# Final merge walk: six rotating PSUM windows with two alternating spare banks, bank opens and closes overlapped with the matmuls, and an earlier LayerNorm shift step in the last hop

A Trainium2 kernel in raw Bass, reviewed for correctness before it was run.

## The reference

~~~python
import numpy as np
import jax
import jax.numpy as jnp
def _softmax(x, axis=-1):
    return jax.nn.softmax(x, axis=axis)
def _gelu(x):
    return jax.nn.gelu(x, approximate=True)
def _silu(x):
    return jax.nn.silu(x)
def _sigmoid(x):
    return jax.nn.sigmoid(x)
def _layernorm(x, axis=-1, eps=1e-05):
    m = jnp.mean(x, axis=axis, keepdims=True)
    v = jnp.var(x, axis=axis, keepdims=True)
    return (x - m) / jnp.sqrt(v + eps)
def _scatter_add(tgt, idx, src, axis=0):
    return tgt.at[idx].add(src)
def _segment_sum(src, seg, n):
    return jax.ops.segment_sum(src, seg, n)
kernel_name = 'mk_gnn_resnorm_d2_gnn_r64_d3580a'
def setup_inputs(seed: int=0):
    np.random.seed(seed)
    _w = jnp.asarray
    def _rec_inputs():
        import jax
        import jax.numpy as jnp
        _gk = jax.random.key(seed)
        x = -0.000202 + 1 * jax.random.normal(jax.random.fold_in(_gk, 1), (50000, 128), jnp.float32)
        src = jax.random.randint(jax.random.fold_in(_gk, 2), (25000,), 0, 50000, jnp.int32)
        dst = jax.random.randint(jax.random.fold_in(_gk, 3), (25000,), 0, 50000, jnp.int32)
        _o = jnp.argsort(dst, stable=True)
        src = src[_o]
        dst = dst[_o]
        edge_attr3_4x1 = jax.random.uniform(jax.random.fold_in(_gk, 12), (25000, 4, 1), jnp.float32, 0.0, 1)
        edge_attr_70 = 0.000111316 + 1.00009 * jax.random.normal(jax.random.fold_in(_gk, 13), (25000, 70), jnp.float32)
        return (x, src, dst, edge_attr3_4x1, edge_attr_70)
    x, src, dst, edge_attr3_4x1, edge_attr_70 = _rec_inputs()
    def _L0_gnn_setup():
        import jax, jax.numpy as jnp
        import numpy as np
        N_NODES = 50000
        IN_C = 128
        OUT_C = 128
        EDGE_F = 65
        N_EDGES = 12500
        EDGE_ATTR_COLS = 70
        key = jax.random.key(seed)
        ks = jax.random.split(key, 10)
        fcat = 3 * IN_C + EDGE_F
        sc = lambda d: 1.0 / np.sqrt(d)
        return {'x': jax.random.normal(ks[0], (N_NODES, IN_C), dtype=jnp.float32), 'edge_index': jax.random.randint(ks[1], (2, N_EDGES), 0, N_NODES, dtype=jnp.int32), 'edge_attr': jax.random.normal(ks[2], (N_EDGES, EDGE_ATTR_COLS), dtype=jnp.float32), 'Wf': jax.random.normal(ks[3], (fcat, IN_C), dtype=jnp.float32) * sc(fcat), 'bf': jnp.zeros((IN_C,), dtype=jnp.float32), 'Wq': jax.random.normal(ks[4], (IN_C, IN_C), dtype=jnp.float32) * sc(IN_C), 'Wk': jax.random.normal(ks[5], (IN_C, IN_C), dtype=jnp.float32) * sc(IN_C), 'Wa': jax.random.normal(ks[6], (IN_C, 1), dtype=jnp.float32) * sc(IN_C), 'Wu': jax.random.normal(ks[7], (IN_C, OUT_C), dtype=jnp.float32) * sc(IN_C), 'bu': jnp.zeros((OUT_C,), dtype=jnp.float32)}
    _L0_gnn_all = _L0_gnn_setup()
    _L0_gnn_in = {k: v for k, v in _L0_gnn_all.items() if k in ('Wf', 'bf', 'Wq', 'Wk', 'Wa', 'Wu', 'bu')}
    del _L0_gnn_all
    def _L1_gnn_setup():
        import jax, jax.numpy as jnp
        import numpy as np
        N_NODES = 50000
        N_EDGES = 12500
        N_HEADS = 4
        FEAT = 128
        key = jax.random.key(seed)
        k1, k2, k3, k4 = jax.random.split(key, 4)
        h = jax.random.normal(k1, (N_NODES, FEAT), dtype=jnp.float32)
        e = jax.random.uniform(k2, (N_EDGES, N_HEADS, 1), dtype=jnp.float32)
        src = jax.random.randint(k3, (N_EDGES,), 0, N_NODES, dtype=jnp.int64)
        dst = jax.random.randint(k4, (N_EDGES,), 0, N_NODES, dtype=jnp.int64)
        return {'h': h, 'e': e, 'src': src, 'dst': dst}
    _L1_gnn_all = _L1_gnn_setup()
    _L1_gnn_in = {k: v for k, v in _L1_gnn_all.items() if k in ()}
    del _L1_gnn_all
    return {'x': x, 'src': src, 'dst': dst, 'edge_attr3_4x1': edge_attr3_4x1, 'edge_attr_70': edge_attr_70, 'L0_gnn_Wf': _L0_gnn_in['Wf'], 'L0_gnn_bf': _L0_gnn_in['bf'], 'L0_gnn_Wq': _L0_gnn_in['Wq'], 'L0_gnn_Wk': _L0_gnn_in['Wk'], 'L0_gnn_Wa': _L0_gnn_in['Wa'], 'L0_gnn_Wu': _L0_gnn_in['Wu'], 'L0_gnn_bu': _L0_gnn_in['bu']}
def reference(x, src, dst, edge_attr3_4x1, edge_attr_70, L0_gnn_Wf, L0_gnn_bf, L0_gnn_Wq, L0_gnn_Wk, L0_gnn_Wa, L0_gnn_Wu, L0_gnn_bu):
    import jax
    import jax.numpy as jnp
    def _L0_gnn_ref(x, edge_index, edge_attr, Wf, bf, Wq, Wk, Wa, Wu, bu):
        import jax, jax.numpy as jnp
        import numpy as np
        N_NODES = 50000
        IN_C = 128
        OUT_C = 128
        EDGE_F = 65
        N_EDGES = 12500
        EDGE_ATTR_COLS = 70
        src = edge_index[0]
        tgt = edge_index[1]
        ni = x[src]
        nj = x[tgt]
        mask = (edge_attr[:, 0:1] < 8).astype(x.dtype)
        fcat = jnp.concatenate([ni, nj, ni - nj, edge_attr[:, :EDGE_F]], axis=1)
        f = jax.nn.elu(fcat @ Wf + bf) * mask
        scale = IN_C ** (-0.5)
        q = ni @ Wq
        k = f @ Wk
        a = jnp.tanh(q * k * scale @ Wa)
        numerator = jnp.exp(a)
        a_sum = jax.ops.segment_sum(a, src, num_segments=N_NODES)
        denominator = jnp.exp(a_sum)[src]
        s = numerator / denominator
        z = s * f
        aggr = jax.ops.segment_sum(z, src, num_segments=N_NODES)
        return (x + aggr) @ Wu + bu
    def _L1_gnn_ref(h, e, src, dst):
        import jax, jax.numpy as jnp
        import numpy as np
        N_NODES = 50000
        N_EDGES = 12500
        N_HEADS = 4
        FEAT = 128
        N = h.shape[0]
        H = e.shape[-2]
        x = h.reshape(N, H, -1)
        src2 = jnp.concatenate([src, dst])
        dst2 = jnp.concatenate([dst, src])
        e2 = jnp.concatenate([e, e], axis=0)
        e_sum = jax.ops.segment_sum(e2, dst2, num_segments=N)
        e2 = e2 / e_sum[dst2]
        gamma = 0.0
        loop = jnp.arange(N, dtype=src.dtype)
        src3 = jnp.concatenate([src2, loop])
        dst3 = jnp.concatenate([dst2, loop])
        e3 = jnp.concatenate([e2, jnp.full((N, H, 1), gamma, dtype=e.dtype)], axis=0)
        e3 = jnp.where((src3 == dst3)[:, None, None], gamma, e3)
        def f(y):
            return jax.ops.segment_sum(y[src3] * e3, dst3, num_segments=N)
        dt = jnp.asarray(1.0, dtype=h.dtype)
        k1 = f(x)
        k2 = f(x + dt * k1 / 3)
        k3 = f(x + dt * (k2 - k1 / 3))
        k4 = f(x + dt * (k1 - k2 + k3))
        y = x + dt * 0.125 * (k1 + 3 * (k2 + k3) + k4)
        return y.reshape(N, -1)
    edge_index = jnp.stack([src, dst])
    x = _layernorm(x + _L0_gnn_ref(x, edge_index, edge_attr_70, L0_gnn_Wf, L0_gnn_bf, L0_gnn_Wq, L0_gnn_Wk, L0_gnn_Wa, L0_gnn_Wu, L0_gnn_bu), axis=-1)
    x = _layernorm(x + _L1_gnn_ref(x, edge_attr3_4x1, src, dst), axis=-1)
    return x
_drawn_inputs = setup_inputs
def setup_inputs(seed=0):
    import zlib
    import numpy as np
    out = dict(_drawn_inputs(seed))
    spreads = {'L0_gnn_bf': (0.0, 0.1), 'L0_gnn_bu': (0.0, 0.1)}
    factors = {'L0_gnn_Wq': 3.77, 'L0_gnn_Wk': 3.805, 'L0_gnn_Wa': 3.708}
    for name, (base, spread) in spreads.items():
        noise = np.random.default_rng([zlib.crc32(name.encode()), seed]).standard_normal(out[name].shape)
        drawn = base * np.exp(spread * noise) if base else spread * noise
        out[name] = jnp.asarray(drawn.astype(out[name].dtype))
    for name, factor in factors.items():
        out[name] = (out[name] * factor).astype(out[name].dtype)
    return out
~~~

## The kernel before

This version passed the check below.

Parts that the change does not touch are left out, as marked.

~~~python
from contextlib import ExitStack
import struct
import concourse.bass as bass
from concourse import mybir
F32 = mybir.dt.float32
I32 = mybir.dt.int32
ALU = mybir.AluOpType
ACT = mybir.ActivationFunctionType
N = 50000
E = 25000
D = 128
H = 4
HF = D // H
EF = 65
AF = 70
EPS = 1e-5
Q = 4
ST = Q * 128
NS = -(-E // ST)
LASTP = (E - (NS - 1) * ST) // Q
LP0 = LASTP // 16 * 16
assert LASTP * Q == E - (NS - 1) * ST
W = 264
FZ, FA, FE, FX = 1, 129, 130, 134
FAR = W - 1
NPT = 6
C = 392
M = 128 * C
B = 8
NB = C // B
SN = 512
EP, EC = 125, 200
MID = (N - 1) / 2
BIAS = 255.5
PAD_ID = 2 * E
PAD = struct.unpack("f", struct.pack("I", int(N - MID + BIAS) << 16 | PAD_ID))[0]
FAR_OFF = float(1 << 20)
FLIPS = {k: 2 if k == 9 else 1 for k in range(1, 17)}
EARLY = [(k, j) for k in range(1, 10) for j in range(k - 1, -1, -1)]
PER_STEP = 9
TURN0 = len(EARLY) // PER_STEP
TURNS = 14
SORT_STEPS = TURN0 + TURNS
AHEAD = 3
DECODE = SORT_STEPS - AHEAD
SORT2 = DECODE + 3
SPREAD = SORT2 + SORT_STEPS
LATE = SPREAD + 2
FAR_STEPS = 8
DR = 3
DC = N // 128 // DR
DMAIN = DC * DR * 128
DREST = N - DMAIN
DSLOTS = 44
BF16 = mybir.dt.bfloat16
BLOCKS = M // 128
FOLD, FB = 98, BLOCKS // 98
STEPS = 792
GROUP = 12
GROUPS = STEPS // GROUP
CHUNK = 21 * GROUP
CHUNKS = -(-STEPS // CHUNK)
WIN3 = 131
SLOT = 512
WIDE = 3 * (D + 1)
SCRATCH = 7 * SLOT
SPARE = 400
WORDS = 24
FIELD = 13
RING = 8
OHS = 4
TRI_OF = GROUP // 3
DNS = 6
def sort_before(k):
    return 1 + sum(FLIPS[i] + 2 * i + (2 if i >= 10 else 0) for i in range(1, k))
SORTED = sort_before(17)
def sort_at(k):
    return k * (k - 1) // 2 % 2
# ... lines 79 to 84 left out
def build(nc, x, src, dst, e_in, Wf, bf, Wa, Wu, bu, x_t, ea_t, ea_0, wqk_in, out):
    rows_e = nc.dram_tensor("rows_e", (2 * E + 8, W), F32).ap()
    pairs = rows_e[0:2 * E, :].rearrange("(e r) w -> e (r w)", r=2)
    sorted_d = nc.dram_tensor("sorted_d", (128 * SN,), F32).ap()
    far_d = nc.dram_tensor("far_d", (128 * SN,), F32).ap()
    x1s = nc.dram_tensor("x1s", (M, D), F32).ap()
    da_d = nc.dram_tensor("da_d", (M, D + 1), F32).ap()
    res_d = nc.dram_tensor("res_d", (M, D), F32).ap()
    u = [nc.dram_tensor(f"u{i}", (M, D), F32).ap() for i in range(3)]
    dn_d = nc.dram_tensor("dn_d", (N, D), F32).ap()
    fin_d = nc.dram_tensor("fin_d", (M, D + 1), F32).ap()
    key_d = nc.dram_tensor("key_d", (M,), F32).ap()
    rel_d = nc.dram_tensor("rel_d", (128, STEPS), F32).ap()
    place_d = nc.dram_tensor("place_d", (STEPS // WORDS, 32), I32).ap()
    total = [nc.dram_tensor(f"total{i}", (M, D), F32).ap() for i in range(2)]
    with ExitStack() as ctx:
        def sb(name, shape, dt=F32, stage=None):
            return (stage or ctx).enter_context(nc.sbuf_tensor(name, shape, dt))
        def sem(name):
            return ctx.enter_context(nc.semaphore(name))
        psum = ctx.enter_context(nc.psum_tensor("psum", [128, 4096], F32))
# ... lines 106 to 208 left out
        with nc.Block(no_gpsimd_drain=True) as block:
            @block.sync
            def _(sp):
# ... lines 212 to 243 left out
                for s in range(NS):
# ... lines 245 to 273 left out
                    if 0 <= k < LATE // FAR_STEPS:
                        for n in range(NPT):
                            last = (k + 1) * FAR_STEPS - 1
                            sp.wait_ge(put_out[(last - n) % NPT], ((last - n) // NPT + 1) * 16)
                        e0, hw = k * FAR_STEPS * ST, SN // 2
                        two = far_pair[:, :].rearrange("p (c w) -> p c w", w=2)
# ... lines 280 to 287 left out
            def _(g):
                g.iota(pos_i[:, :], [[1, SN]], base=0, channel_multiplier=0).then_inc(iota_done, 1)
                g.iota(part_i[:, :], [[0, 1]], base=0, channel_multiplier=1).then_inc(iota_done, 1)
                g.iota(id_i[:, :, :], [[1, 2], [2, EC]], base=0, channel_multiplier=2 * EC).then_inc(iota_done, 1)
                for s in range(NS):
                    i = s % NPT
                    if s == 0:
                        g.wait_ge(idx_a, 32)
                    if s == 2:
                        g.iota(row_i[:, :], [[1, C]], base=0, channel_multiplier=C).then_inc(iota_done, 1)
                        g.wait_ge(idx_b, 32)
                    if s == 12:
# ... lines 300 to 428 left out
            def _(v):
# ... lines 430 to 448 left out
                def encode(n, at, payload, to, P, K):
                    v.wait_ge(enc_set, at)
                    v.tensor_scalar(side_sign[0:P, 0:K], n, float(N // 2), 2.0, ALU.is_ge, ALU.mult).then_inc(enc_set, 1)
                    v.wait_ge(enc_set, at + 1)
                    v.tensor_scalar(side_sign[0:P, 0:K], side_sign[0:P, 0:K], -1.0, None, ALU.add).then_inc(enc_set, 1)
# ... lines 454 to 488 left out
                def compare(n, a, s, count):
                    v.wait_ge(srt_set[n], count)
                    lo, hi = (srt[a][:, :].rearrange("p (g t s) -> p g t s", t=2, s=s)[:, :, i, :] for i in range(2))
                    lo_out, hi_out = (srt[1 - a][:, :].rearrange("p (g t s) -> p g t s", t=2, s=s)[:, :, i, :]
                                      for i in range(2))
                    v.tensor_tensor(lo_out, lo, hi, ALU.min).then_inc(srt_set[n], 1)
                    v.tensor_tensor(hi_out, lo, hi, ALU.max).then_inc(srt_set[n], 1)
                def flip(n, k):
                    v.wait_ge(srt_set[n], sort_before(k))
# ... lines 498 to 570 left out
                def chains():
# ... lines 572 to 578 left out
                    v.wait_ge(end_set, 3)
                    v.tensor_tensor(ends_here[:, :], ends_here[:, :], tmp1[:, :], ALU.max).then_inc(end_set, 1)
                    v.wait_ge(end_set, 4)
                    v.tensor_scalar(first_b[:, :], ones[:, 0:128], ends_here[:, 0:1], first_f[:, 0:1], ALU.mult, ALU.mult
                                    ).then_inc(end_set, 1)
                def end_rows():
# ... lines 585 to 601 left out
                    for i in range(9):
                        v.wait_ge(end_set, 12 + i)
                        a, b = at[i % 2], at[1 - i % 2]
                        v.tensor_tensor(b[:, 0:C], a[:, 0:C], a[:, 2 ** i:C + 2 ** i], ALU.min).then_inc(end_set, 1)
                    v.wait_ge(end_set, 21)
                    v.tensor_copy(end_i[:, :], end_b[:, 0:C]).then_inc(enc_set, 1)
# ... lines 608 to 703 left out
        NG = 5
# ... lines 705 to 718 left out
        NP = NB + 1
# ... lines 720 to 870 left out
        def own_vector(v):
# ... lines 872 to 977 left out
            v.memset(cross_sum[:, :], 0.0)
            v.tensor_tensor(skip[:, :], not_last[:, :], is_end[:, :], ALU.max).then_inc(idx_set, 1)
            v.tensor_scalar(skip1[:, :], ends_here[:, :], -FAR_OFF, FAR_OFF, ALU.mult, ALU.add).then_inc(idx_set, 1)
            v.wait_ge(idx_set, 2)
# ... lines 982 to 1016 left out
        def d_load(sp, k):
            if 0 <= k <= DC:
                P, RR = d_shape(k)
# ... lines 1020 to 1023 left out
        def d_store(sp, k):
            if 0 <= k <= DC:
                P, RR = d_shape(k)
                sp.wait_ge(d_normed_set, k + 1)
                sp.dma_start(d_rows(dn_d, k), d_normed[k % 4][0:P, 0:RR, :]).then_inc(d_out[k % 4], 16)
        def d_tensor(pe, k):
            if k > DC:
                return
            P, RR = d_shape(k)
# ... lines 1033 to 1042 left out
        def d_scalar(act, k):
            if 3 <= k <= DC + 3:
                n = k - 3
                P, RR = d_shape(n)
# ... lines 1047 to 1052 left out
            if 4 <= k <= DC + 4:
                n = k - 4
                P, RR = d_shape(n)
# ... lines 1056 to 1062 left out
        def d_add(v, k):
            if 2 <= k <= DC + 2:
                n = k - 2
                P, RR = d_shape(n)
# ... lines 1067 to 1072 left out
        def d_statistics(v, k):
            if 2 <= k <= DC + 2:
                n = k - 2
                P, RR = d_shape(n)
# ... lines 1077 to 1080 left out
        def d_shifts(v, k):
            if 3 <= k <= DC + 3:
                n = k - 3
                P, RR = d_shape(n)
# ... lines 1085 to 1087 left out
        def d_moments(v, k):
            if 2 <= k <= DC + 2:
                n = k - 2
                P, RR = d_shape(n)
# ... lines 1092 to 1106 left out
        def o_scale(act, k):
# ... lines 1108 to 1114 left out
            t.then_inc(o_normed, 1)
        def o_shifts(v, k):
            v.wait_ge(o_rstd, k + 1)
            v.tensor_tensor(rstd[k % 3][:, :], rstd[k % 3][:, :], keep[:, k * B:(k + 1) * B], ALU.mult).then_inc(o_shift, 1)
# ... lines 1119 to 1143 left out
        walk_set, walk_mm, walk_in, walk_out = msg_w_set, masked_set, put_out[5], far_out
        base, walk_in0, walk_out0 = NS, put_count(5), 16 + LATE // FAR_STEPS * 16
        fin_f, res_f, tn_f = ([t[:, :, :].rearrange("p j f -> p (j f)") for t in a] for a in (fin, res, tn))
        BATCHES, TRIS = BLOCKS // B, STEPS // 3
        block_keys = fin_f[0][0:FOLD, 0:FB * 128].rearrange("p (g q) -> p g q", g=FB)
        last_keys, last_at = fin_f[0][0:1, 520:520 + BATCHES], fin_f[0][0:1, 580:580 + BATCHES]
        at_close = fin_f[0][0:1, 640:640 + TRIS].bitcast(I32)
        picks = fin_f[1][0:FOLD, 0:FB * CHUNK].rearrange("p (g k) -> p g k", g=FB)
        moved = fin_f[1][0:1, 0:TRIS].bitcast(I32)
        need_a, need_b = need[0:1, 0:GROUPS], need[0:1, GROUPS:2 * GROUPS]
        at_block = fin_f[2][0:1, 0:STEPS].bitcast(I32)
        block_at, win3 = res_f[0][:, 0:STEPS], res_f[0][:, STEPS + 1:STEPS + 1 + WIN3]
        rel = res_f[1][:, 0:STEPS]
        rel_t, rel_i = res_f[2][:, 0:CHUNK], res_f[2][:, CHUNK:2 * CHUNK].bitcast(I32)
        win_f = res_f[2][0:1, 2 * CHUNK:2 * CHUNK + WIN3]
        at_open = res_f[2][0:1, 640:640 + TRIS].bitcast(I32)
        window, third, place = (t[0:1, 0:STEPS].bitcast(I32) for t in tn_f)
        walk = bank[7]
        SETUP, PER = 6, 2 * FB + 6
        WALK1 = 3
        WINB = WALK1 + 3 * CHUNKS
        ROWB = WINB + 2
        OUTB = ROWB + 9
        N_WIN, N_ROW = SETUP + CHUNKS * PER, SETUP + CHUNKS * PER + FB + 13
        N_WALK = N_ROW + 31
        def chunk(x):
            return slice(x * CHUNK, min((x + 1) * CHUNK, STEPS))
        def places_sync(sp, b):
            if b == 1:
                for i in range(3):
                    sp.wait_ge(x1_out[(NP - 1 - i) % 3], times(NP - 1 - i, 3) * 16)
                sp.dma_start(key_d.rearrange("(p c) -> p c", c=C), keyf[:, :]).then_inc(walk_out, 16)
                sp.wait_ge(walk_out, walk_out0 + 16)
                sp.dma_start(block_keys, key_d.rearrange("(g r q) -> r g q", g=FB, q=128)).then_inc(walk_in, 16)
                sp.dma_start(last_keys, key_d.rearrange("(c k) -> k c", k=B * 128)[B * 128 - 1:B * 128, :],
                             allow_slow_non_contiguous=True).then_inc(walk_in, 16)
            if b == OUTB:
                sp.wait_ge(walk_set, base + N_WALK)
                sp.dma_start(rel_d[:, :], rel).then_inc(walk_out, 16)
                sp.dma_start(place_d[:, 0:WORDS].unsqueeze(0), place.rearrange("o (g k) -> o g k", k=WORDS)).then_inc(walk_out, 16)
                sp.dma_start(place_d[:, WORDS:32].unsqueeze(0), at_open.rearrange("o (g k) -> o g k", k=WORDS // 3)
                             ).then_inc(walk_out, 16)
            if b == NB:
                sp.wait_ge(walk_out, walk_out0 + 16 + 16 * 3)
        def places_tensor(pe, b):
            x, stage_of = (b - WALK1) // 3, (b - WALK1) % 3
            if 0 <= x < CHUNKS and stage_of < 2:
                n = chunk(x).stop - chunk(x).start
                if stage_of == 0:
                    pe.wait_ge(walk_set, base + SETUP + x * PER + FB + 1)
                    for g in range(FB):
                        t = pe.matmul(walk[:, 0:n], ones[0:FOLD, 0:128], picks[:, g, 0:n], start=g == 0, stop=g == FB - 1)
                else:
                    pe.wait_ge(walk_set, base + SETUP + x * PER + 2 * FB + 2)
                    for g in range(FB):
                        t = pe.matmul(walk[:, 256:256 + n], block_keys[:, g, :], picks[:, g, 0:n], start=g == 0,
                                      stop=g == FB - 1)
                t.then_inc(walk_mm, 1)
            if b == WINB:
                pe.wait_ge(walk_set, base + N_WIN + FB)
                for g in range(FB):
                    t = pe.matmul(walk[:, 0:WIN3], ones[0:FOLD, 0:128], picks[:, g, 0:WIN3], start=g == 0, stop=g == FB - 1)
                t.then_inc(walk_mm, 1)
        def places_vector(v, b):
            SHR = ALU.logical_shift_right
            def so_far(n):
                v.wait_ge(walk_set, base + n)
            def next_op(n, out, a, s1, op, s2=None, op2=None):
                so_far(n)
# ... lines 1213 to 1217 left out
            if b == WALK1 - 1:
                v.wait_ge(walk_in, walk_in0 + 32)
                v.tensor_copy(bin_i[0:FOLD, :], block_keys[:, :, 127]).then_inc(walk_set, 1)
                v.tensor_scalar(block_no[:, :], pos[:, 0:FB], float(FOLD), part[:, 0:1], ALU.mult, ALU.add).then_inc(walk_set, 1)
                v.tensor_scalar(win3, pos[:, 0:WIN3], 3.0, 2.0, ALU.mult, ALU.add).then_inc(walk_set, 1)
                next_op(3, bin_i[0:FOLD, :], bin_i[0:FOLD, :], 7, SHR)
                so_far(4)
# ... lines 1225 to 1227 left out
            if 0 <= x < CHUNKS:
# ... lines 1229 to 1235 left out
                elif stage_of == 1:
                    v.wait_ge(walk_mm, base + 2 * x + 1)
                    v.tensor_copy(block_at[:, chunk(x)], walk[:, 0:n]).then_inc(walk_set, 1)
                    so_far(at + FB + 2)
                    for g in range(FB):
                        v.tensor_scalar(picks[:, g, 0:n], block_at[0:FOLD, chunk(x)], block_no[0:FOLD, g:g + 1], None,
                                        ALU.is_equal).then_inc(walk_set, 1)
                else:
                    at += 2 * FB + 2
                    v.wait_ge(walk_mm, base + 2 * x + 2)
                    so_far(at)
                    v.scalar_tensor_tensor(rel_t[:, 0:n], block_at[:, chunk(x)], 128.0, walk[:, 256:256 + n], ALU.mult,
                                           ALU.add).then_inc(walk_set, 1)
                    so_far(at + 1)
                    v.scalar_tensor_tensor(rel_t[:, 0:n], pos[:, 0:n], -128.0, rel_t[:, 0:n], ALU.mult, ALU.add
                                           ).then_inc(walk_set, 1)
                    next_op(at + 2, rel_i[:, 0:n], rel_t[:, 0:n], -128.0 * k0, ALU.add)
                    so_far(at + 3)
                    v.tensor_copy(rel[:, chunk(x)], rel_i[:, 0:n]).then_inc(walk_set, 1)
            at = N_WIN
            if b == WINB:
                so_far(at)
                for g in range(FB):
                    v.tensor_scalar(picks[:, g, 0:WIN3], win3[0:FOLD, :], bins[0:FOLD, g:g + 1], None, ALU.is_ge
                                    ).then_inc(walk_set, 1)
            at += FB
            if b == WINB + 1:
                v.wait_ge(walk_mm, base + 2 * CHUNKS + 1)
                so_far(at)
                v.tensor_tensor(win_f, win3[0:1, :], walk[0:1, 0:WIN3], ALU.add).then_inc(walk_set, 1)
                next_op(at + 1, closing[:, :], win_f, 1.0, ALU.add)
                next_op(at + 2, closing[:, :], closing[:, :], 21846.0, ALU.mult)
                next_op(at + 3, closing[:, :], closing[:, :], 16, SHR)
                next_op(at + 4, closing[:, :], closing[:, :], float(1 + base), ALU.add)
                so_far(at + 5)
                v.memset(closing[:, WIN3 - 1:WIN3], TRIS + 1 + base).then_inc(walk_set, 1)
                v.tensor_copy(freeing[:, :], last_keys).then_inc(walk_set, 1)
                next_op(at + 7, freeing[:, :], freeing[:, :], 7, SHR)
                next_op(at + 8, last_at, pos[0:1, 0:BATCHES], float(B), ALU.mult, float(B - 1), ALU.add)
                so_far(at + 9)
                v.tensor_tensor(freeing[:, :], freeing[:, :], last_at, ALU.add).then_inc(walk_set, 1)
                next_op(at + 10, freeing[:, :], freeing[:, :], 21846.0, ALU.mult)
                next_op(at + 11, freeing[:, :], freeing[:, :], 16, SHR)
                next_op(at + 12, freeing[:, :], freeing[:, :], float(1 + base), ALU.add)
            at += 13
            by_group = [t.rearrange("o (g k) -> o g k", k=GROUP)[:, :, GROUP - 1] for t in (block_at[0:1, :], third)]
            last_of = [t.rearrange("o (g k) -> o g k", k=3)[:, :, 2] for t in (third, place)]
            if b == ROWB:
                so_far(at)
                v.tensor_copy(at_block, block_at[0:1, :]).then_inc(walk_set, 1)
                next_op(at + 1, at_block, at_block, 63, ALU.bitwise_and)
                next_op(at + 2, at_block, at_block, float(D + 1), ALU.mult)
            if b == ROWB + 1:
                so_far(at + 3)
                v.tensor_tensor(window[:, 0:SN], pos[0:1, :], block_at[0:1, 0:SN], ALU.subtract).then_inc(walk_set, 1)
                v.scalar_tensor_tensor(window[:, SN:STEPS], pos[0:1, 0:STEPS - SN], float(SN), block_at[0:1, SN:STEPS],
                                       ALU.add, ALU.subtract).then_inc(walk_set, 1)
                next_op(at + 5, window, window, float(WIN3 * 3 - 3), ALU.min)
                next_op(at + 6, third, window, 21846.0, ALU.mult)
            if b == ROWB + 2:
                next_op(at + 7, third, third, 16, SHR)
                so_far(at + 8)
                v.scalar_tensor_tensor(window, third, -3.0, window, ALU.mult, ALU.add).then_inc(walk_set, 1)
                next_op(at + 9, window, window, float(D + 1), ALU.mult)
            if b == ROWB + 3:
                next_op(at + 10, place, third, 9363.0, ALU.mult)
                next_op(at + 11, place, place, 16, SHR)
                so_far(at + 12)
                v.scalar_tensor_tensor(place, place, -7.0, third, ALU.mult, ALU.add).then_inc(walk_set, 1)
            if b == ROWB + 4:
                next_op(at + 13, place, place, float(SLOT), ALU.mult)
                so_far(at + 14)
                v.memset(moved, 0).then_inc(walk_set, 1)
                so_far(at + 15)
                v.tensor_tensor(moved[:, 1:TRIS], last_of[0][:, 1:TRIS], last_of[0][:, 0:TRIS - 1], ALU.subtract
                                ).then_inc(walk_set, 1)
                so_far(at + 16)
                v.scalar_tensor_tensor(at_open, last_of[1], -float(SCRATCH), moved, ALU.add, ALU.mult).then_inc(walk_set, 1)
                v.memset(at_close, SCRATCH + SPARE).then_inc(walk_set, 1)
                so_far(at + 18)
                v.scalar_tensor_tensor(at_close[:, 1:TRIS], last_of[1][:, 0:TRIS - 1], -float(SCRATCH), moved[:, 1:TRIS],
                                       ALU.add, ALU.mult).then_inc(walk_set, 1)
            if b == ROWB + 5:
                next_op(at + 19, at_open, at_open, float(SCRATCH + SPARE), ALU.add)
                next_op(at + 20, at_close[:, 1:TRIS], at_close[:, 1:TRIS], float(SCRATCH + SPARE), ALU.add)
                next_op(at + 21, at_open, at_open, FIELD, ALU.logical_shift_left)
                so_far(at + 22)
                v.tensor_tensor(at_open, at_open, at_close, ALU.bitwise_or).then_inc(walk_set, 1)
                so_far(at + 23)
                v.tensor_tensor(place, place, window, ALU.add).then_inc(walk_set, 1)
            if b == ROWB + 6:
                next_op(at + 24, place, place, FIELD, ALU.logical_shift_left)
                so_far(at + 25)
                v.tensor_tensor(place, place, at_block, ALU.bitwise_or).then_inc(walk_set, 1)
                next_op(at + 26, need_a, by_group[0], float(BLOCKS - 1), ALU.min)
                next_op(at + 27, need_a, need_a, 3, SHR)
                next_op(at + 28, need_a, need_a, float(1 + base), ALU.add)
                next_op(at + 29, need_b, by_group[1], -6.0, ALU.add, 0.0, ALU.max)
                next_op(at + 30, need_b, need_b, float(base), ALU.add)
        PIECES = [(b, 0, B) for b in range(NB - 1)] + [(NB - 1, 0, B // 2), (NB - 1, B // 2, B)]
        NPC = len(PIECES)
        RUNS = 2 * NPC - 1
        g_in = [sem(f"h_g_in{i}") for i in range(4)]
        t_in = [sem(f"h_t_in{i}") for i in range(3)]
        u_out = [sem(f"h_u_out{i}") for i in range(3)]
        t_out = [sem(f"h_t_out{i}") for i in range(3)]
        (g_part, z_part, us_part, u_part_out) = (
            sem("h_" + n) for n in ("g_part", "z_part", "us_part", "u_part_out"))
        (z_set, run_set, us_set, shared_set, tn_set, last_kept, carried, x_set, x_out, on_set) = (
            sem("h_" + n) for n in ("z_set", "run_set", "us_set", "shared_set", "tn_set",
                                    "last_kept", "carried", "x_set", "x_out", "on_set"))
        def hop(h):
            source = x1s if h == 0 else u[h - 1]
            share = (1.0, 0.5, 1.0 / 6, 1.0 / 24)[h]
            so_far = (None, u[0], total[0], total[1])[h]
            target = (None, total[0], total[1], None)[h]
            def dense_at(b):
                if h < 3 and 1 <= b <= (DC + 5 - 2 * DSLOTS if h == 2 else DSLOTS):
                    return h * DSLOTS + b - 1
                return None
# ... lines 1356 to 1374 left out
            def hop_sync(sp):
# ... lines 1376 to 1380 left out
                for b in range(NB + 1):
                    if h and b < NB:
                        if h > 1 or b >= 3:
                            sp.wait_ge(tn_set, (t0 + b - 2) * 2)
                        sp.dma_start(tp[b % 3], rows(so_far, b)).then_inc(t_in[b % 3], 16)
                        if h == 3:
                            if b >= 3:
# ... lines 1388 to 1496 left out
            def hop_vector(v):
# ... lines 1498 to 1545 left out
                for b in range(NB - 1):
# ... lines 1547 to 1565 left out
                    if h < 3 and b >= 3:
                        v.wait_ge(u_out[b % 3], slot(b, 3, h) * 16)
                    if h and b >= 3:
                        v.wait_ge(shared_set, ((h - 1) * (NB - 1) + b - 2) * 2)
                    divide(b).then_inc(us_set, 1)
                    if k is not None:
                        d_moments(v, k)
                    if h == 3 and b >= 1:
                        o_statistics(v, b - 1)
                    if h == 3 and b >= 2:
                        o_shifts(v, b - 2)
                    if h == 3 and b >= 1:
                        o_moments(v, b - 1)
                    if h == 0:
# ... lines 1580 to 1598 left out
                    v.scalar_tensor_tensor(tn[b % 3][:, 0:m, :], us[b % 3][:, 0:m, :], share, tp[b % 3][:, 0:m, :],
                                           ALU.mult, ALU.add)
                if h == 3:
                    o_rows(v, b - 1)
                    o_shifts(v, b - 2)
                    o_statistics(v, b - 1)
                    o_moments(v, b - 1)
                v.wait_ge(g_in[b % 4], landed(b))
                weigh(i + 1).then_inc(z_set, 1)
                v.wait_ge(z_set, done + b + 1)
                go_on(i + 1)
                add_up_runs(i + 1)
                keep_last(i + 1)
                divide(i + 1).then_inc(us_set, 1)
                if h == 3:
                    v.wait_ge(us_set, done + b + 1)
                    v.scalar_tensor_tensor(tn[b % 3][:, m:B, :], us[b % 3][:, m:B, :], share, tp[b % 3][:, m:B, :],
                                           ALU.mult, ALU.add).then_inc(tn_set, 2)
                if h == 3:
                    o_rows(v, b)
                    o_shifts(v, b - 1)
                    o_statistics(v, b)
                    o_moments(v, b)
                v.wait_ge(carried, h + 1)
                v.tensor_tensor(cross[:, :].rearrange("p (h f) -> p h f", h=H),
                                carry.rearrange("p (h f) -> p h f", h=H),
                                inv_first[:, :].unsqueeze(2).to_broadcast([128, H, HF]), ALU.mult
                                ).then_inc(x_set, 1)
                if h:
                    v.wait_ge(x_set, 2 * h)
                    v.scalar_tensor_tensor(cross_sum[:, :], cross[:, :], share, cross_sum[:, :], ALU.mult, ALU.add
                                           ).then_inc(x_set, 1)
                if 1 <= h <= 2:
# ... lines 1632 to 1637 left out
                if h == 3:
                    o_shifts(v, b)
            return hop_sync, hop_gpsimd, hop_tensor, hop_scalar, hop_vector
        hops = [hop(h) for h in range(4)]
# ... lines 1642 to 1687 left out
        no_sum = sb("no_sum", [128, 1])
        def w_shape(m):
            return (128, 3) if m < WIN3 - 1 else (N - 128 * 3 * m, 1)
        def w_rows(a, m):
            P, w = w_shape(m)
            return a[384 * m:384 * m + P * w, :].rearrange("(w n) f -> n w f", w=w)
        with nc.Block(no_gpsimd_drain=True) as block:
# ... lines 1695 to 1714 left out
            def _(v):
                v.memset(none[:, :], 0.0).then_inc(has_none, 1)
                v.memset(no_sum[:, :], 0.0).then_inc(has_none, 1)
                v.memset(psum[:, 0:SCRATCH], 0.0).then_inc(has_none, 1)
                v.wait_ge(table_in, table_in0 + 32)
                for g in range(GROUPS):
# ... lines 1721 to 1728 left out
                    if g == 2:
                        v.wait_ge(f_log, 4)
                        v.scalar_tensor_tensor(shift1[:, :], mv1[:, 0:1], -1.0, rstd1[:, :], ALU.mult, ALU.mult
                                               ).then_inc(f_norm, 1)
                    n_loaded = v.value_load(need[0:1, g:g + 1], min_val=1, max_val=base + BATCHES)
                    n_evicted = v.value_load(need[0:1, GROUPS + g:GROUPS + g + 1], min_val=1, max_val=base + WIN3)
                    if g >= OHS:
                        v.wait_ge(closed, base + TRI_OF * (g - OHS + 1))
                    v.wait_ge(loaded, n_loaded)
                    v.wait_ge(evicted, n_evicted)
                    v.tensor_tensor(hot[g % OHS][:, :, :], pos[:, 0:128].unsqueeze(1).to_broadcast([128, GROUP, 128]),
                                    rel_s[:, g * GROUP:(g + 1) * GROUP].unsqueeze(2).to_broadcast([128, GROUP, 128]),
                                    ALU.is_equal).then_inc(oh_set, 1)
            @block.tensor
            def _(pe):
                pe.wait_ge(has_none, has_none0 + 3)
                pe.wait_ge(table_in, table_in0 + 32)
                def open_bank(at):
                    pe.matmul(psum[:, at], none[:, 0:128], none[:, 0:2], start=True, stop=False)
                def close_bank(at):
                    pe.matmul(psum[:, at], none[:, 0:128], none[:, 0:2], start=False, stop=True).then_inc(closed, 1)
                open_bank(slice(SPARE, SPARE + 2))
                for n in range(STEPS // WORDS):
                    _, word = nc.values_load_multi_w_load_instructions(
                        place_s[0:1, 32 * n:32 * n + 32], (mybir.EngineType.PE,), min_val=0,
                        max_val=(SCRATCH + SPARE + 1 << FIELD) - 1,
                        skip_runtime_bounds_check_because="built from counts of blocks and windows")
                    for tri in range(WORDS // 3):
                        g = n * 2 + tri // TRI_OF
                        if tri % TRI_OF == 0:
                            pe.wait_ge(oh_set, base + g + 1)
                        at = word[WORDS + tri]
                        open_bank(bass.ds((at >> FIELD).with_bounds(min_val=0, max_val=SCRATCH + SPARE), 2))
                        for k in range(3 * tri, 3 * tri + 3):
                            pe.matmul(psum[:, bass.ds((word[k] >> FIELD).with_bounds(min_val=0, max_val=SCRATCH - D - 1), D + 1)],
                                      hot[g % OHS][:, k % GROUP, :],
                                      ring[:, bass.ds(word[k] & ((1 << FIELD) - 1), D + 1)], start=False, stop=False)
                        close_bank(bass.ds((at & ((1 << FIELD) - 1)).with_bounds(min_val=0, max_val=SCRATCH + SPARE), 2))
                last = (WIN3 - 1) % 7 * SLOT + SPARE
                close_bank(slice(last, last + 2))
            @block.scalar
            def _(act):
                def load(m):
                    P, w = w_shape(m)
                    i = m % DNS
                    if m >= DNS:
                        act.wait_ge(rows_of[i], rows_of0[i] + m // DNS * 32)
                    act.dma_start(nodes[i][0:P, 0:w, :], w_rows(dn_d, m)).then_inc(rows_of[i], 16)
                def store(m):
                    P, w = w_shape(m)
                    i = m % DNS
                    act.wait_ge(blended, base + m + 1)
                    act.dma_start(w_rows(out, m), nodes[i][0:P, 0:w, :]).then_inc(rows_of[i], 16)
                for m in range(3):
                    load(m)
                act.wait_ge(f_norm, 7)
                act.activation(log_v1[:, :], mv1[:, 1:2], ACT.Ln, bias=eps_t[:, 0:1]).then_inc(f_log, 1)
                act.wait_ge(f_log, 3)
                act.activation(rstd1[:, :], log_v1[:, :], ACT.Exp, scale=-0.5).then_inc(f_log, 1)
                act.wait_ge(has_none, has_none0 + 3)
                for m in range(WIN3 + 2):
                    if m < WIN3:
                        if m >= 4:
                            act.wait_ge(blended, base + m - 3)
                        done = act.value_load(closing[0:1, m:m + 1], min_val=1, max_val=base + TRIS + 1)
                        act.wait_ge(closed, done)
                        at, w = m % 7 * SLOT, w_shape(m)[1] * (D + 1)
                        act.copy(sums_of[m % 4][:, :, :].rearrange("p w f -> p (w f)")[:, 0:w], psum[:, at:at + w]).then_inc(taken, 1)
                        act.wait_ge(taken, taken0 + m + 1)
                        act.copy(psum[:, at:at + WIDE], no_sum[:, 0:1].to_broadcast([128, WIDE])).then_inc(evicted, 1)
                    if m >= 2:
                        store(m - 2)
                    if m + 3 < WIN3:
                        load(m + 3)
                act.wait_ge(f_norm, 8)
                act.activation(new1[:, :], res1[:, :], ACT.Identity, bias=shift1[:, 0:1], scale=rstd1[:, 0:1]
                               ).then_inc(f_new, 1)
            @block.gpsimd
            def _(g):
                for m in range(WIN3):
                    P, w = w_shape(m)
                    i = m % DNS
                    t = sums_of[m % 4]
                    g.wait_ge(evicted, base + m + 1)
                    g.tensor_scalar(rest[m % 2][:, 0:w], t[:, 0:w, D], -1.0, 1.0, ALU.mult, ALU.add).then_inc(has_set, 1)
                    g.wait_ge(rows_of[i], rows_of0[i] + m // DNS * 32 + 16)
                    g.wait_ge(has_set, base + 2 * m + 1)
                    g.tensor_tensor(nodes[i][0:P, 0:w, :], nodes[i][0:P, 0:w, :],
                                    rest[m % 2][0:P, 0:w].unsqueeze(2).to_broadcast([P, w, D]), ALU.mult).then_inc(has_set, 1)
                    g.wait_ge(has_set, base + 2 * m + 2)
                    g.tensor_tensor(nodes[i][0:P, 0:w, :], nodes[i][0:P, 0:w, :], t[0:P, 0:w, 0:D], ALU.add
                                    ).then_inc(blended, 1)
                bound = g.to_reg(N - 1)
                for m in range(WIN3 - DNS, WIN3):
                    g.wait_ge(rows_of[m % DNS], rows_of0[m % DNS] + (m // DNS + 1) * 32)
                g.wait_ge(f_new, 2)
                g.indirect_dma_start(out[:, :], bass.IndirectOffsetOnAxis(ap=fix_idx[:, 0:1], axis=0), new1[:, :], None,
                                     bounds_check=bound, oob_is_err=False).then_inc(f_out, 16)
                g.wait_ge(f_out, 32)
_INS = ['x', 'src', 'dst', 'edge_attr3_4x1', 'L0_gnn_Wf', 'L0_gnn_bf', 'L0_gnn_Wa', 'L0_gnn_Wu', 'L0_gnn_bu']
def kernel(**inputs):
# ... lines 1830 to 1835 left out
    for name in _INS:
        a = _np.ascontiguousarray(inputs[name])
        arrays[f"in_{name}_dram"] = a
        args.append(nc.dram_tensor(f"in_{name}_dram", a.shape, _mybir.dt.from_np(a.dtype), kind="ExternalInput").ap())
# ... lines 1840 to 1844 left out
    args.append(nc.dram_tensor("x_t_dram", x_t.shape, _mybir.dt.from_np(x_t.dtype), kind="ExternalInput").ap())
# ... lines 1846 to 1851 left out
    for name, a in more.items():
        arrays[name] = _np.ascontiguousarray(a)
        args.append(nc.dram_tensor(name, a.shape, _mybir.dt.from_np(a.dtype), kind="ExternalInput").ap())
    args.append(nc.dram_tensor("out_0_dram", (N, D), _mybir.dt.float32, kind="ExternalOutput").ap())
# ... lines 1856 to 1859 left out
~~~

## The change

The final scatter stage accumulates windows of node rows in rotating PSUM banks and marks each triple of steps with a tiny opening and closing matmul. The change cuts the rotation from seven banks to six, so that banks 6 and 7 serve as spares for even and odd triples. A triple's open can then be issued inside the previous triple, and its close inside the next one, between real matmuls. The place tables, the eviction requirement and the semaphore totals are recomputed to match. In the last hop, `o_shifts(v, b - 1)` moves ahead of `keep_last` to fill a gap on the Vector engine.

~~~diff
--- before.py
+++ after.py
@@ -62,9 +62,10 @@
 CHUNKS = -(-STEPS // CHUNK)
 WIN3 = 131
 SLOT = 512
 WIDE = 3 * (D + 1)
-SCRATCH = 7 * SLOT
+BANKS = 6
+SCRATCH = BANKS * SLOT
 SPARE = 400
 WORDS = 24
 FIELD = 13
 RING = 8
@@ -1164,9 +1165,9 @@
         WINB = WALK1 + 3 * CHUNKS
         ROWB = WINB + 2
         OUTB = ROWB + 9
         N_WIN, N_ROW = SETUP + CHUNKS * PER, SETUP + CHUNKS * PER + FB + 13
-        N_WALK = N_ROW + 31
+        N_WALK = N_ROW + 36
         def chunk(x):
             return slice(x * CHUNK, min((x + 1) * CHUNK, STEPS))
         def places_sync(sp, b):
             if b == 1:
@@ -1277,8 +1278,10 @@
                 next_op(at + 10, freeing[:, :], freeing[:, :], 21846.0, ALU.mult)
                 next_op(at + 11, freeing[:, :], freeing[:, :], 16, SHR)
                 next_op(at + 12, freeing[:, :], freeing[:, :], float(1 + base), ALU.add)
             at += 13
+            def every_other(t):
+                return [t.rearrange("o (i k) -> o i k", k=2)[:, :, odd] for odd in range(2)]
             by_group = [t.rearrange("o (g k) -> o g k", k=GROUP)[:, :, GROUP - 1] for t in (block_at[0:1, :], third)]
             last_of = [t.rearrange("o (g k) -> o g k", k=3)[:, :, 2] for t in (third, place)]
             if b == ROWB:
                 so_far(at)
@@ -1297,42 +1300,50 @@
                 so_far(at + 8)
                 v.scalar_tensor_tensor(window, third, -3.0, window, ALU.mult, ALU.add).then_inc(walk_set, 1)
                 next_op(at + 9, window, window, float(D + 1), ALU.mult)
             if b == ROWB + 3:
-                next_op(at + 10, place, third, 9363.0, ALU.mult)
+                next_op(at + 10, place, third, 10923.0, ALU.mult)
                 next_op(at + 11, place, place, 16, SHR)
                 so_far(at + 12)
-                v.scalar_tensor_tensor(place, place, -7.0, third, ALU.mult, ALU.add).then_inc(walk_set, 1)
+                v.scalar_tensor_tensor(place, place, -float(BANKS), third, ALU.mult, ALU.add).then_inc(walk_set, 1)
             if b == ROWB + 4:
                 next_op(at + 13, place, place, float(SLOT), ALU.mult)
                 so_far(at + 14)
                 v.memset(moved, 0).then_inc(walk_set, 1)
                 so_far(at + 15)
                 v.tensor_tensor(moved[:, 1:TRIS], last_of[0][:, 1:TRIS], last_of[0][:, 0:TRIS - 1], ALU.subtract
                                 ).then_inc(walk_set, 1)
                 so_far(at + 16)
-                v.scalar_tensor_tensor(at_open, last_of[1], -float(SCRATCH), moved, ALU.add, ALU.mult).then_inc(walk_set, 1)
-                v.memset(at_close, SCRATCH + SPARE).then_inc(walk_set, 1)
-                so_far(at + 18)
-                v.scalar_tensor_tensor(at_close[:, 1:TRIS], last_of[1][:, 0:TRIS - 1], -float(SCRATCH), moved[:, 1:TRIS],
-                                       ALU.add, ALU.mult).then_inc(walk_set, 1)
+                for odd in range(2):
+                    v.scalar_tensor_tensor(every_other(at_open)[odd], every_other(last_of[1])[odd], -float(SCRATCH + odd * SLOT),
+                                           every_other(moved)[odd], ALU.add, ALU.mult).then_inc(walk_set, 1)
+                    v.tensor_copy(every_other(at_close)[odd][:, 0:1], every_other(moved)[odd][:, 0:1]).then_inc(walk_set, 1)
+                so_far(at + 20)
+                v.scalar_tensor_tensor(every_other(at_close)[0][:, 1:TRIS // 2], every_other(last_of[1])[1][:, 0:TRIS // 2 - 1],
+                                       -float(SCRATCH), every_other(moved)[0][:, 1:TRIS // 2], ALU.add, ALU.mult
+                                       ).then_inc(walk_set, 1)
+                v.scalar_tensor_tensor(every_other(at_close)[1], every_other(last_of[1])[0], -float(SCRATCH + SLOT),
+                                       every_other(moved)[1], ALU.add, ALU.mult).then_inc(walk_set, 1)
             if b == ROWB + 5:
-                next_op(at + 19, at_open, at_open, float(SCRATCH + SPARE), ALU.add)
-                next_op(at + 20, at_close[:, 1:TRIS], at_close[:, 1:TRIS], float(SCRATCH + SPARE), ALU.add)
-                next_op(at + 21, at_open, at_open, FIELD, ALU.logical_shift_left)
-                so_far(at + 22)
+                for odd in range(2):
+                    next_op(at + 22, every_other(at_open)[odd], every_other(at_open)[odd],
+                            float(SCRATCH + odd * SLOT + SPARE), ALU.add)
+                    next_op(at + 22, every_other(at_close)[odd], every_other(at_close)[odd],
+                            float(SCRATCH + odd * SLOT + SPARE), ALU.add)
+                next_op(at + 26, at_open, at_open, FIELD, ALU.logical_shift_left)
+                so_far(at + 27)
                 v.tensor_tensor(at_open, at_open, at_close, ALU.bitwise_or).then_inc(walk_set, 1)
-                so_far(at + 23)
+                so_far(at + 28)
                 v.tensor_tensor(place, place, window, ALU.add).then_inc(walk_set, 1)
             if b == ROWB + 6:
-                next_op(at + 24, place, place, FIELD, ALU.logical_shift_left)
-                so_far(at + 25)
+                next_op(at + 29, place, place, FIELD, ALU.logical_shift_left)
+                so_far(at + 30)
                 v.tensor_tensor(place, place, at_block, ALU.bitwise_or).then_inc(walk_set, 1)
-                next_op(at + 26, need_a, by_group[0], float(BLOCKS - 1), ALU.min)
-                next_op(at + 27, need_a, need_a, 3, SHR)
-                next_op(at + 28, need_a, need_a, float(1 + base), ALU.add)
-                next_op(at + 29, need_b, by_group[1], -6.0, ALU.add, 0.0, ALU.max)
-                next_op(at + 30, need_b, need_b, float(base), ALU.add)
+                next_op(at + 31, need_a, by_group[0], float(BLOCKS - 1), ALU.min)
+                next_op(at + 32, need_a, need_a, 3, SHR)
+                next_op(at + 33, need_a, need_a, float(1 + base), ALU.add)
+                next_op(at + 34, need_b, by_group[1], -4.0, ALU.add, 0.0, ALU.max)
+                next_op(at + 35, need_b, need_b, float(base), ALU.add)
         PIECES = [(b, 0, B) for b in range(NB - 1)] + [(NB - 1, 0, B // 2), (NB - 1, B // 2, B)]
         NPC = len(PIECES)
         RUNS = 2 * NPC - 1
         g_in = [sem(f"h_g_in{i}") for i in range(4)]
@@ -1607,17 +1618,18 @@
                 weigh(i + 1).then_inc(z_set, 1)
                 v.wait_ge(z_set, done + b + 1)
                 go_on(i + 1)
                 add_up_runs(i + 1)
+                if h == 3:
+                    o_shifts(v, b - 1)
                 keep_last(i + 1)
                 divide(i + 1).then_inc(us_set, 1)
                 if h == 3:
                     v.wait_ge(us_set, done + b + 1)
                     v.scalar_tensor_tensor(tn[b % 3][:, m:B, :], us[b % 3][:, m:B, :], share, tp[b % 3][:, m:B, :],
                                            ALU.mult, ALU.add).then_inc(tn_set, 2)
                 if h == 3:
                     o_rows(v, b)
-                    o_shifts(v, b - 1)
                     o_statistics(v, b)
                     o_moments(v, b)
                 v.wait_ge(carried, h + 1)
                 v.tensor_tensor(cross[:, :].rearrange("p (h f) -> p h f", h=H),
@@ -1746,26 +1758,35 @@
                 def open_bank(at):
                     pe.matmul(psum[:, at], none[:, 0:128], none[:, 0:2], start=True, stop=False)
                 def close_bank(at):
                     pe.matmul(psum[:, at], none[:, 0:128], none[:, 0:2], start=False, stop=True).then_inc(closed, 1)
+                def opens(word, tri):
+                    return bass.ds((word[WORDS + tri] >> FIELD).with_bounds(min_val=0, max_val=SCRATCH + SLOT + SPARE), 2)
+                def closes(word, tri):
+                    return bass.ds((word[WORDS + tri] & ((1 << FIELD) - 1)).with_bounds(min_val=0, max_val=SCRATCH + SLOT + SPARE), 2)
                 open_bank(slice(SPARE, SPARE + 2))
                 for n in range(STEPS // WORDS):
                     _, word = nc.values_load_multi_w_load_instructions(
                         place_s[0:1, 32 * n:32 * n + 32], (mybir.EngineType.PE,), min_val=0,
-                        max_val=(SCRATCH + SPARE + 1 << FIELD) - 1,
+                        max_val=(SCRATCH + SLOT + SPARE + 1 << FIELD) - 1,
                         skip_runtime_bounds_check_because="built from counts of blocks and windows")
                     for tri in range(WORDS // 3):
                         g = n * 2 + tri // TRI_OF
                         if tri % TRI_OF == 0:
                             pe.wait_ge(oh_set, base + g + 1)
-                        at = word[WORDS + tri]
-                        open_bank(bass.ds((at >> FIELD).with_bounds(min_val=0, max_val=SCRATCH + SPARE), 2))
+                        if tri == 0:
+                            open_bank(opens(word, tri))
                         for k in range(3 * tri, 3 * tri + 3):
                             pe.matmul(psum[:, bass.ds((word[k] >> FIELD).with_bounds(min_val=0, max_val=SCRATCH - D - 1), D + 1)],
                                       hot[g % OHS][:, k % GROUP, :],
                                       ring[:, bass.ds(word[k] & ((1 << FIELD) - 1), D + 1)], start=False, stop=False)
-                        close_bank(bass.ds((at & ((1 << FIELD) - 1)).with_bounds(min_val=0, max_val=SCRATCH + SPARE), 2))
-                last = (WIN3 - 1) % 7 * SLOT + SPARE
+                            if k % 3 == 0 and tri % TRI_OF > 0:
+                                close_bank(closes(word, tri - 1))
+                            if k % 3 == 1 and tri + 1 < WORDS // 3:
+                                open_bank(opens(word, tri + 1))
+                        if tri % TRI_OF == TRI_OF - 1:
+                            close_bank(closes(word, tri))
+                last = (WIN3 - 1) % BANKS * SLOT + SPARE
                 close_bank(slice(last, last + 2))
             @block.scalar
             def _(act):
                 def load(m):
@@ -1791,9 +1812,9 @@
                         if m >= 4:
                             act.wait_ge(blended, base + m - 3)
                         done = act.value_load(closing[0:1, m:m + 1], min_val=1, max_val=base + TRIS + 1)
                         act.wait_ge(closed, done)
-                        at, w = m % 7 * SLOT, w_shape(m)[1] * (D + 1)
+                        at, w = m % BANKS * SLOT, w_shape(m)[1] * (D + 1)
                         act.copy(sums_of[m % 4][:, :, :].rearrange("p w f -> p (w f)")[:, 0:w], psum[:, at:at + w]).then_inc(taken, 1)
                         act.wait_ge(taken, taken0 + m + 1)
                         act.copy(psum[:, at:at + WIDE], no_sum[:, 0:1].to_broadcast([128, WIDE])).then_inc(evicted, 1)
                     if m >= 2:
~~~

## The check

The check is the build for the chip, then a run in the instruction-level simulator with its race detector on. The run must end, and the outputs must be finite and agree with the reference within bounds. The ways it can end:

A. it passes
B. a data race: two accesses to the same memory (SBUF, PSUM or DRAM) that nothing orders, a PSUM bank conflict among them
C. a semaphore race: a wait that different increments can meet, or an increment or clear that is not ordered with a wait and can change what the wait sees
D. deadlock or hang: instructions wait on each other for ever, whether the build finds the cycle, the simulator stops, or the run times out
E. NaN or inf turns up in an output or on the way
F. wrong values: finite, but they differ from the reference by more than the check allows
G. a read of memory that was never written or still holds another tile's data, or an access out of bounds
H. the build refuses the kernel: no space, an operand or instruction that the hardware rules do not allow, or a check of the builder such as low-precision accumulation
I. the chip stops the program with an error

## The review, before the run

**Open/close pairing.** Triple t now runs mm0, `close_bank(closes(word, tri - 1))`, mm1, `open_bank(opens(word, tri + 1))`, mm2. The close of t itself comes at its own end when `tri % TRI_OF == TRI_OF - 1`.
- Each of the 264 triples closes exactly once and in order, and the final close makes 265 = `TRIS + 1`.
- `closed` >= t+1 still implies that all matmuls of triple t are done. `closing`, `freeing` and the `hot` reuse wait `base + TRI_OF * (g - OHS + 1)` therefore keep their meaning.
- A group's four closes all fall inside the group, before the next `oh_set` wait, so no close is stranded behind a wait.

**Spare banks.** open(t+1) now precedes close(t), but their parities differ: columns 3472 (bank 6) and 3984 (bank 7). open(t+1) and close(t-1) share a parity, and the close is issued at least one matmul earlier. At word edges close 7 precedes the next open 0. The spares need no memset, because the start matmul overwrites the two columns that the close then adds to.

**Early opening of a live bank.** The Trainium skill's PSUM page says a first matmul clears the written-bits of the whole bank. An early open must therefore never hit a bank in use.
- Three steps advance `third` by at most 1, so `moved` is 0 or 1.
- A group ending at window m may open m+1, whose bank last held m-5. That needs `evicted` >= m-4, and `need_b` uses exactly `-4.0`. PE inherits the ordering through `oh_set`.
- At m=5 the requirement is 1, so window 0 is evicted before bank 0 reopens.
- Windows m-1, m and m+1 occupy different banks out of six.

**Deadlock over evictions.** Twelve steps move `third` by at most 4. A group that starts after window p waits for at most p evictions. Window p-1 closed in the previous group, and the Scalar and GpSimd chain does not wait on that Vector group. The wait can be met.

**Tables.**
- 10923·6 = 65538, so `>> 16` divides exactly for `third` <= 130 (130 gives 21).
- `at_close` even entries from 2 take the odd `last_of[1]` one back. Odd entries take the even one.
- Entry 0 is copied from `moved[0]` = 0 and becomes the even spare. Entry 1 is copied, then overwritten after `so_far(at + 20)`.
- `place` is still bank·512 at that point; `window` is added later.
- Subtracting and re-adding `SCRATCH + odd * SLOT` gives bank + `SPARE` or the spare of the right parity.

**Counts.** `ROWB + 4` goes 13→14→15→16, then four increments to 20 and two to 22. `ROWB + 5` adds four to 26, then 27, 28, 29. `ROWB + 6` ends at 36 = `N_WALK - N_ROW`. Every read waits for its producers' count. The four adds sharing `at + 22` touch disjoint elements.

**Bounds.** The largest offset is 3984+2 <= 4096 and fits 13 bits. The largest matmul place is 5·512+258 = 2818 <= 2943. The packed maximum of 3985<<13 equals the old one. The last bank is 130 % 6 = 4, opened by its own move.

**Memset and eviction.** `psum[:, 0:SCRATCH]` covers all six windows. Eviction zeroes 387 columns, clear of column 400. PE still waits `has_none0 + 3`, so its first write to bank 6 keeps the earlier ordering.

**Access patterns.** Splitting a stride-3 pattern into strides 6 and 3 is ordinary. All operands sit on partition 0, and the values are exact in fp32.

**Least trust: `o_shifts(v, b - 1)`.** It waits `o_rstd` >= b before `keep_last` and `divide(i + 1)`. It would hang if the Scalar engine's code, not shown, waited on that divide before producing this `rstd`. The moments it needs come from `o_moments(v, b - 1)` in the first piece. For the last block Vector writes `tn` itself, and the `shared_set` counts cover only NB-1 blocks per hop, so a Scalar wait there is unlikely. The order of the `o_shifts` calls is unchanged.

Chances: A 81%, B 5%, C 2%, D 6%, E 0.5%, F 3%, G 1%, H 1%, I 0.5%.

Forecast: A

## The result

The version passed the check. It also gave the right result on a Trainium2 chip.

## Which parts matter

Each of these was run through the same check:

- the change without its part at lines 1313 to 1611 (from `v.scalar_tensor_tensor(at_open, last_of[1], -float(SCRATCH), moved, AL`) of the kernel before: deadlocked ("DeadlockException: Deadlock detected! / simulate(): machine quiescent with 11 timeline(s) still parked — deadlock: /   core 0 I-15724: parked on SemWait { wait: SyncWait { sync_type: semaphore, id: 208, ant_name: Some("d_mv_set"), wait_mode: sem_ge_imm, wait_value: Some(27), wait_reg: None }, receive_overhead_ns: 8 }")

## Why

**Counts.** The rewritten table code must raise `walk_set` exactly as far as Sync waits.
- `ROWB + 4` takes the offset from 13 to 16 (`place`, `moved`, then the subtract). Four increments then reach 20 and two more reach 22.
- `ROWB + 5` adds four, to 26, then 27, 28 and 29. `ROWB + 6` ends at 36, which equals `N_WALK = N_ROW + 36`.

The run with a part left out bears on this. Lines 1313 to 1611 start at the old `at_open` instruction and reach the place where `o_shifts(v, b - 1)` is inserted. Without that part the old code returns: 17 after `at_open`, 19 after `at_close`, 24 after `ROWB + 5`, 31 at the end. `N_WALK` keeps its 36.

In code order, Vector makes its last walk increment in trip `ROWB + 6`. Sync's `sp.wait_ge(walk_set, base + N_WALK)` stands in trip `OUTB`, which is `ROWB + 9`. Sync therefore waits for five increments that no instruction makes.

The message prints one of 11 parked timelines, a wait for 27 on `d_mv_set`. The likely link is that Sync, held at `OUTB`, issues no further stores of `u[0]`, so Vector stops at its `u_out` wait ahead of `d_moments`. That link runs through lines left out. The same variant also loses `o_shifts(v, b - 1)` entirely, since its removal below stays. That call belongs to `h == 3`, where `dense_at` returns `None`, so it is the less likely cause of this message.

**Two spares.** Except at word edges, open(t+1) is now issued before close(t). With a single spare bank, the second start would clear the written-bits of a group still open, a case the Trainium skill's PSUM page describes. Where `moved` is 0, the tables give even triples column 3472 and odd triples 3984. open(t+1) uses a spare of the other parity than triple t's, and close(t-1) has been issued at least one matmul earlier.

**Reopening a live window.** At `tri == 3` the code opens triple 4 before the next group's `oh_set` wait. A group ending in window m can thus open m+1, whose bank last held m-5. Windows 0 to m-5 must be evicted, which is m-4 evictions, and `by_group[1], -4.0` asks for that. Vector waits `evicted` before raising `oh_set`, and Tensor waits `oh_set`. With `-5.0`, window m-5 could still be in its bank when the start matmul lands (not run).

**Late close.** A triple with `moved` set ends in the new window, so the next triple's first matmul does not write the old one. Closes stay in triple order, and each group's last close precedes the next `oh_set` wait. `closing`, `freeing` and the `hot` reuse wait still count finished triples.

**Numbers.** `third` is at most 130, and multiplying by 10923 and shifting by 16 gives the exact quotient by 6. The last window's bank is 130 % 6 = 4, which the final `close_bank` names.

**The moved `o_shifts`.** It waits `o_rstd` >= b. The moments of block b-1 are issued by Vector in the preceding piece, and the calls keep the order b-2, b-1, b. The passing run shows the wait is met. Scalar's side is left out above.

**Not settled.** No run isolates the spare parity, the `-4.0` or the moved `o_shifts`; the variant stopped on something else first. Whether the change saves time is not shown.

## On a chip

The result states that this version gave the right values on a Trainium2 chip, so little stays open for these inputs. By the PSUM page, two engines collide on a bank and quadrant only when their accesses overlap in time, and near the edge of the overlap a read can be wrong with no error raised. Safety under other timing rests on the `evicted`, `oh_set` and `closed` waits in the code rather than on that run.

## The review in hindsight

The forecast was right. The deciding steps were the recount ending "`ROWB + 6` ends at 36 = `N_WALK - N_ROW`" and the working of the eviction requirement: a group ending at window m may open m+1, so `evicted` must reach m-4. The first is the coupling that the variant with a part left out most likely broke, since there 31 increments met a wait for 36.

The second was the subtle place. An opening matmul can belong to the next group and be issued before that group's wait, and the review allowed for this extra window, though without naming the line that causes it (`tri + 1 < WORDS // 3`).

The review gave least trust to the moved `o_shifts`. Scalar's side could not be seen, and the doubt was stated as such. No real flaw shows.

## What to carry to other kernels

When a chain of semaphore-counted steps gains or loses instructions, recount every increment to the end and compare it with the constant that another engine waits for. Here a variant that left the final count at 36 with 31 increments deadlocked, and the wait printed was on a different semaphore. When accumulation groups are made to overlap, check that no start matmul falls in a bank with an open group, because by the PSUM page it clears the written-bits of the whole bank in the quadrants it writes. Include starts issued ahead of the next group's wait when working out how many evictions must come first.
